# A change to a kernel

A Trainium2 kernel in Tile for eight cores. Each change is traced through the code before it is run; then its result is given, and at the end why.

## The inputs

From the reference program:

~~~python
kernel_name = 'mk_seq_postln_d1_jaxref_r4_a902ff'
_drawn_inputs = setup_float32
def setup_float32(seed: int=0):
    np.random.seed(seed)
    _w = jnp.asarray
    def _L0_attn_setup():
        import jax, jax.numpy as jnp
        import numpy as np
        DIM = 256
        N_HEADS = 16
        HEAD_DIM = DIM // N_HEADS
        SCALE = HEAD_DIM ** (-0.5)
        key = jax.random.key(0)
        k1, k2, k3 = jax.random.split(key, 3)
        x = jax.random.normal(k1, (4, 512, DIM), dtype=jnp.float32)
        w_qkv = jax.random.normal(k2, (DIM, 3 * DIM), dtype=jnp.float32) * DIM ** (-0.5)
        w_proj = jax.random.normal(k3, (DIM, DIM), dtype=jnp.float32) * DIM ** (-0.5)
        b_proj = jnp.zeros((DIM,), dtype=jnp.float32)
        return {'x': x, 'w_qkv': w_qkv, 'w_proj': w_proj, 'b_proj': b_proj}
    _L0_attn_in = _L0_attn_setup()
    def _L0_ffn_setup():
        import jax, jax.numpy as jnp
        import numpy as np
        B, C, D = (2, 512, 256)
        I = 512
        E, K = (8, 2)
        CF = 1.25
        key = jax.random.key(0)
        k1, k2, k3, k4 = jax.random.split(key, 4)
        scale = 0.02
        return {'hidden_states': jax.random.normal(k1, (B, C, D), jnp.float32), 'Wg': jax.random.normal(k2, (E, D), jnp.float32) * scale, 'W1': jax.random.normal(k3, (E, D, 2 * I), jnp.float32) * scale, 'W2': jax.random.normal(k4, (E, I, D), jnp.float32) * scale}
    _L0_ffn_in = _L0_ffn_setup()
    _d = {'L0_attn_x': _L0_attn_in['x'], 'L0_attn_w_qkv': _L0_attn_in['w_qkv'], 'L0_attn_w_proj': _L0_attn_in['w_proj'], 'L0_attn_b_proj': _L0_attn_in['b_proj'], 'L0_ffn_Wg': _L0_ffn_in['Wg'], 'L0_ffn_W1': _L0_ffn_in['W1'], 'L0_ffn_W2': _L0_ffn_in['W2']}
    _x0 = _d['L0_attn_x']
    _d['L0_attn_x'] = jax.random.normal(jax.random.fold_in(jax.random.key(0), 1), (32, 512, 256), dtype=_x0.dtype)
    del _x0
    return _d
def setup_float32(seed=0):
    import zlib
    import numpy as np
    out = dict(_drawn_inputs(seed))
    spreads = {'L0_attn_b_proj': (0.0, 0.1)}
    factors = {'L0_ffn_Wg': 3.652, 'L0_ffn_W1': 3.188, 'L0_ffn_W2': 3.181}
    for name, (base, spread) in spreads.items():
        noise = np.random.default_rng([zlib.crc32(name.encode()), seed]).standard_normal(out[name].shape)
        drawn = base * np.exp(spread * noise) if base else spread * noise
        out[name] = jnp.asarray(drawn.astype(out[name].dtype))
    for name, factor in factors.items():
        out[name] = (out[name] * factor).astype(out[name].dtype)
    return out
def setup_inputs():
    return {k: jnp.asarray(v).astype(jnp.bfloat16) for k, v in setup_float32(0).items()}
~~~

## The kernel

This version passes the check below.

~~~python
from concourse import mybir, bass
from concourse.bass import IndirectOffsetOnAxis
from concourse.ap import dram_disjoint_views
from concourse.libnrt import PhysicalAddress
from concourse.replica_groups import get_dma_mask_from_physical, logical_to_physical_core_id
BF = mybir.dt.bfloat16
F32 = mybir.dt.float32
I32 = mybir.dt.int32
U32 = mybir.dt.uint32
AF = mybir.ActivationFunctionType
ALU = mybir.AluOpType
AX = mybir.AxisListType
ET = mybir.EngineType
EPS = 1e-5
NB = 4
NT = 16
NU = 2
UOF = [0, 0, 0, 1]
UB0 = [UOF.index(u) for u in range(NU)]
UBL = [NB - 1 - UOF[::-1].index(u) for u in range(NU)]
UT0 = [4 * b for b in UB0]
UT = [4 * UOF.count(u) for u in range(NU)]
R = 128 * max(UT)
R1 = R + 128
NJ = [2 * n + 7 for n in UT]
NJM = max(NJ)
TRASH = 256 * max(UT)
W = 260
CAP = 5120
DEN_LO = 1e-24
DEN_HI = 1e33
HP = 400
SYNC = mybir.DependencyInfo(mybir.DependencyClass.Sync, mybir.DependencyReason.DATA)
NOSYNC = mybir.DependencyInfo(mybir.DependencyClass.NoSync, mybir.DependencyReason.DATA)
WHY = "the value is clamped or a count where it is made"
def input_shard_spec():
    return {"L0_attn_x": (("core_a", "core_b", "hbm"), None, None)}
def kernel(tc, ins, outs):
    nc = tc.nc
    x_d = ins["L0_attn_x"]
    wqkv_d = ins["L0_attn_w_qkv"]
    wp_d = ins["L0_attn_w_proj"]
    bp_d = ins["L0_attn_b_proj"]
    wg_d = ins["L0_ffn_Wg"]
    w1_d = ins["L0_ffn_W1"]
    w2_d = ins["L0_ffn_W2"]
    out = outs[0]
    from contextlib import ExitStack
    st = ExitStack()
    cp = st.enter_context(tc.sbuf_pool(name="const", bufs=1))
    ps = st.enter_context(tc.tile_pool(name="ps", bufs=1, space=bass.MemoryType.PSUM))
    dr = st.enter_context(tc.tile_pool(name="dr", bufs=1, space=bass.MemoryType.DRAM))
    def pm(shape, dt=F32):
        return ps.tile(shape, dt, tag="m", bufs=3, name="m")
    V, G, S, P = nc.vector, nc.gpsimd, nc.scalar, nc.tensor
    ident = cp.tile([128, 128], BF, name="ident")
    G.memset(ident[:], 0.0)
    G.affine_select(out=ident[:], in_=ident[:], compare_op=ALU.not_equal, fill=1.0, base=0,
                    pattern=[[-1, 128]], channel_multiplier=1)
    x_sb = [cp.tile([128, 4, 256], BF, name=f"x_sb{b}") for b in range(NB)]
    def load_x(b):
        nc.sync.dma_start(out=x_sb[b][:], in_=x_d[b].rearrange("(t p) d -> p t d", p=128))
    load_x(0)
    wq_raw = cp.tile([128, 2, 768], BF, name="wq_raw")
    nc.scalar.dma_start(out=wq_raw[:], in_=wqkv_d.rearrange("(c p) f -> p c f", p=128))
    for b in range(1, NB):
        load_x(b)
    wp_pad = cp.tile([128, 4, 264], BF, name="wp_pad")
    G.memset(wp_pad[:], 0.0)
    wp_v = wp_d.rearrange("(m q a p r) d -> p q r m a d", m=2, q=2, a=2, p=2)
    wg_raw = cp.tile([8, 256], BF, name="wg_raw")
    brow = cp.tile([1, 8], BF, name="brow")
    bias = cp.tile([128, 256], BF, name="bias")
    bT = cp.tile([128, 2], BF, name="bT")
    for j in range(4):
        for m in range(2):
            nc.sync.dma_start(out=wp_pad[32 * j:32 * j + 16, 2 * m:2 * m + 2, 0:256], in_=wp_v[j // 2][j % 2][:, m])
    nc.sync.dma_start(out=wg_raw[:], in_=wg_d[:, :])
    nc.sync.dma_start(out=bias[:], in_=bp_d[:].unsqueeze(0).to_broadcast([128, 256]))
    nc.sync.dma_start(out=bT[:], in_=bp_d.rearrange("(c p) -> p c", p=128))
    hrow = cp.tile([128, 4], F32, name="hrow")
    for a in range(4):
        V.tensor_reduce(hrow[:, a:a + 1], ident[:].rearrange("p (j a r) -> p j a r", a=4, r=16)[:, :, a, :],
                        axis=AX.XY, op=ALU.add)
    v_aug = [cp.tile([128, 4, 16, 32], BF, name=f"v_aug{b}") for b in range(2)]
    for b in range(2):
        G.memset(v_aug[b][:], 1.0)
    upper = cp.tile([128, 128], BF, name="upper")
    G.memset(upper[:], 0.0)
    G.affine_select(out=upper[:], in_=upper[:], compare_op=ALU.is_ge, fill=1.0, base=0,
                    pattern=[[-1, 128]], channel_multiplier=1)
    ones = cp.tile([128, 128], BF, name="ones")
    V.memset(ones[:], 1.0)
    it = cp.tile([128, 8], I32, name="it")
    G.iota(it[:], pattern=[[-1, 8]], base=8, channel_multiplier=0)
    w8 = cp.tile([128, 8], F32, name="w8")
    V.tensor_copy(w8[:], it[:])
    i8 = cp.tile([128, 8], F32, name="i8")
    V.tensor_scalar(i8[:], w8[:], -1.0, 8.0, op0=ALU.mult, op1=ALU.add)
    er = cp.tile([128, 8], F32, name="er")
    V.tensor_scalar(er[:], i8[:], float(R1), None, op0=ALU.mult)
    negh = cp.tile([128, 4], F32, name="negh")
    V.memset(negh[:], -0.5)
    itj = cp.tile([128, NJM], I32, name="itj")
    G.iota(itj[:], pattern=[[1, NJM]], base=0, channel_multiplier=0)
    jt = cp.tile([128, NJM], F32, name="jt")
    V.tensor_copy(jt[:], itj[:])
    itr = cp.tile([128, 8, 8], I32, name="itr")
    G.iota(itr[:], pattern=[[1, 8], [-1, 8]], base=0, channel_multiplier=0)
    tri = cp.tile([128, 8, 8], F32, name="tri")
    V.tensor_scalar(tri[:], itr[:], 0.0, None, op0=ALU.is_gt)
    reset = cp.tile([128, 8, 5], F32, name="reset")
    V.memset(reset[:], 1.0)
    V.memset(reset[:, :, 0:1], 0.0)
    zero = cp.tile([128, 15, W], BF, name="zero")
    V.memset(zero[:], 0.0)
    V.tensor_scalar(zero[:, :, 257], jt[:, 0:15], 16.0, float(TRASH), op0=ALU.mult, op1=ALU.add)
    xf = cp.tile([128, NT, W // 2], F32, name="xf")
    x1 = xf[:].bitcast(BF)
    itt = cp.tile([128, NT], I32, name="itt")
    for u in range(NU):
        G.iota(itt[:, UT0[u]:UT0[u] + UT[u]], pattern=[[256, UT[u]]], base=0, channel_multiplier=2)
    V.tensor_copy(xf[:, :, 128], itt[:])
    mv = cp.tile([128, NT, 2], F32, name="mv")
    rstd = cp.tile([128, NT], F32, name="rstd")
    lraw = cp.tile([128, NT, 8], F32, name="lraw")
    den = cp.tile([128, NB, 4, 16], F32, name="den")
    oh = [cp.tile([128, NT, 8], F32, name=f"oh{k}") for k in range(2)]
    dl = cp.tile([128, NT], F32, name="dl")
    slot = cp.tile([128, NT, 8], F32, name="slot")
    tidx = cp.tile([128, NT, 8], U32, name="tidx")
    tval = cp.tile([128, NT, 8], F32, name="tval")
    gt = [cp.tile([128, NT], F32, name=f"gt{k}") for k in range(2)]
    cum = [cp.tile([128, 8, 5], F32, name=f"cum{b}") for b in range(NB)]
    cnt = [c[:, :, 4] for c in cum]
    wreg = [cp.tile([1, NJ[u]], I32, name=f"wreg{u}") for u in range(NU)]
    rreg = [cp.tile([1, NJ[u]], I32, name=f"rreg{u}") for u in range(NU)]
    ej = [cp.tile([128, NJ[u]], F32, name=f"ej{u}") for u in range(NU)]
    wall = cp.tile([128, 8, 3072], BF, name="wall")
    wallf = wall[:].rearrange("p e f -> p (e f)")
    xs_d = [dr.tile([8 * R1 + 7 * 128, W], BF, name=f"xs_d{u}") for u in range(NU)]
    yt_d = [dr.tile([TRASH + 16 * 15, 256], BF, name=f"yt_d{u}") for u in range(NU)]
    for u in range(NU):
        nc.sync.dma_start(out=xs_d[u][8 * R1:, :].rearrange("(i p) d -> p i d", p=128), in_=zero[:, 8:15, :])
    xviews = [dram_disjoint_views(xs_d[u], 8) for u in range(NU)]
    wgT = cp.tile([128, 2, 8], BF, name="wgT")
    swg = cp.tile([128, 8], F32, name="swg")
    def setup_proj():
        for c in range(2):
            t = pm([128, 8], BF)
            P.transpose(t[:], wg_raw[:, 128 * c:128 * c + 128], ident[0:8, 0:8])
            V.tensor_copy(wgT[:, c, :], t[:])
        yield 500
        for g in range(4):
            t = pm([128, 2, 128], BF)
            for c in range(2):
                P.transpose(t[:, c, :], wp_pad[:, g, 128 * c:128 * c + 128], ident[:])
            wpT = ap.tile([128, 2, 128], BF, name="wpT", bufs=2)
            V.tensor_copy(wpT[:], t[:])
            yield 500
            t2 = pm([128, 8])
            for c in range(2):
                P.matmul(t2[:], lhsT=wpT[:, c, :], rhs=wgT[:, c, :], start=c == 0, stop=c == 1)
            V.tensor_copy(wp_pad[:, g, 256:264], t2[:])
        yield 500
        t = pm([1, 8])
        for c in range(2):
            P.matmul(t[:], lhsT=bT[:, c:c + 1], rhs=wgT[:, c, :], start=c == 0, stop=c == 1)
        V.tensor_copy(brow[:], t[:])
        t = pm([128, 8])
        for c in range(2):
            P.matmul(t[:], lhsT=ones[:], rhs=wgT[:, c, :], start=c == 0, stop=c == 1)
        V.tensor_scalar(swg[:], t[:], -1.0, None, op0=ALU.mult)
        yield 200
    def clear_xs(u, tag):
        er_ = rp.tile([1, 8], I32, name="crow", bufs=1)
        V.tensor_copy(er_[:], cnt[UBL[u]][0:1])
        yield
        rr = nc.values_load_multi_w_load_instructions(er_[:], engines=[ET.SP], min_val=0, max_val=8 * R1 - 128,
                                                      skip_runtime_bounds_check_because=WHY)[1]
        for e, r in enumerate(rr):
            i = nc.sync.dma_start(out=xviews[u][e][bass.ds(r, 128), :], in_=zero[:, e, :])
            tc.declare_no_dep(i.ins, group=f"scatter{u}{tag}", reason="no assignment has a slot there")
    def weights():
        for e in range(8):
            for c in range(2):
                yield wall[:, e, 1024 * c:1024 * c + 1024], w1_d[e][128 * c:128 * c + 128, :]
            yield wall[:, e, 2048:3072].rearrange("p (c d) -> p c d", c=4), w2_d[e].rearrange("(c p) d -> p c d", p=128)
    weight_pieces = list(weights())
    def load_weights(n=1):
        for dst, src in [weight_pieces.pop(0) for _ in range(min(n, len(weight_pieces)))]:
            i = G.dma_start(out=dst, in_=src)
            if "qk" in T:
                tc.add_manual_dep(i.ins, T["qk"].ins.name, SYNC, reason="small transfers stay quick")
    T = {"guard": False, "here": 0, "credit": 0}
    def few(n, g):
        return g if T["guard"] else n
    def prep_items(b):
        def xt():
            xT = ap.tile([128, 2, 512], BF, name="xT", bufs=few(3, 1))
            T["xT", b] = xT
            for c in range(2):
                t = pm([128, 512], BF)
                for k in range(4):
                    P.transpose(t[:, 128 * k:128 * k + 128], x_sb[b][:, k, 128 * c:128 * c + 128], ident[:])
                (S.copy if b == 0 and c else V.tensor_copy)(xT[:, c, :], t[:])
                yield 512
        def v(k):
            xT = T["xT", b]
            t = pm([128, 2, 256])
            for s in range(2):
                for c in range(2):
                    P.matmul(t[:, s, :], lhsT=xT[:, c, 128 * (k + s):128 * (k + s) + 128], rhs=wq_raw[:, c, 512:768],
                             start=c == 0, stop=c == 1)
                    yield 256
            V.tensor_copy(v_aug[b % 2][:, k:k + 2, :, 0:16], t[:].rearrange("p s (h r) -> p s h r", r=16))
        def q(m):
            if m == 0:
                T["q", b] = ap.tile([128, 2, 512], BF, name="q", bufs=2)
            t = pm([128, 512])
            for c in range(2):
                P.matmul(t[:], lhsT=wq_raw[:, c, 128 * m:128 * m + 128], rhs=T["xT", b][:, c, :], start=c == 0, stop=c == 1)
                yield 512
            V.tensor_copy(T["q", b][:, m, :], t[:])
        def k(m):
            if m == 0:
                T["k", b] = ap.tile([128, 8, 512], BF, name="k", bufs=2)
            t = pm([128, 512])
            for c in range(2):
                P.matmul(t[:], lhsT=wq_raw[:, c, 256 + 128 * m:384 + 128 * m], rhs=T["xT", b][:, c, :], start=c == 0, stop=c == 1)
                yield 512
            kf = ap.tile([128, 512], BF, name="kf", bufs=few(2, 1))
            (S.copy if b == 0 and m == 0 else V.tensor_copy)(kf[:], t[:])
            for a in range(4):
                (G if a > 1 and b % 2 else V).tensor_scalar(T["k", b][:, 4 * m + a, :], kf[:], hrow[:, a:a + 1], None, op0=ALU.mult)
        return dict(x=xt(), q0=q(0), k0=k(0), v0=v(0), v2=v(2), q1=q(1), k1=k(1))
    def prep_order(d):
        return [d[k] for k in ("x", "q0", "k0", "v0", "v2", "q1", "k1")]
    queue = []
    dq = []
    def need(*key):
        while not T.get(key):
            assert dq, key
            small()
    def small(n=1):
        while dq and n > 0:
            try:
                next(dq[0])
                n -= 1
            except StopIteration:
                dq.pop(0)
    def pump(cols):
        T["credit"] = min(T["credit"] + cols, cols)
        while queue and T["credit"] > 0:
            try:
                T["credit"] -= next(queue[0])
            except StopIteration:
                queue.pop(0)
    def drain():
        run(*queue)
        queue.clear()
        T["credit"] = 0
    def run(*gens):
        for g in gens:
            for _ in g:
                pass
    def prep_guard(b):
        xT = T["xT", b]
        indcol = ap.tile([128, 1], F32, name="indcol")
        V.tensor_reduce(indcol[:], ident[:].rearrange("p (j r) -> p j r", r=32)[:, :, 16], axis=AX.X, op=ALU.add)
        pads = []
        for i in range(2):
            dst = ap.tile([128, 8, 512], BF, name="k", bufs=2)
            for g in range(4):
                m, a = g // 2, g % 2
                w = ap.tile([128, 2, 4, 32], BF, name="wpad", bufs=1)
                V.memset(w[:], 0.0)
                for c in range(2):
                    for j in range(4):
                        h = 256 * i + 128 * m + 64 * (j % 2) + 32 * a + 16 * (j // 2)
                        V.tensor_copy(w[:, c, j, 0:16], wq_raw[:, c, h:h + 16])
                t = pm([128, 512])
                for c in range(2):
                    P.matmul(t[:], lhsT=w[:, c].rearrange("p j r -> p (j r)"), rhs=xT[:, c, :], start=c == 0, stop=c == 1)
                if i == 0:
                    V.tensor_copy(dst[:, g, :], t[:])
                else:
                    V.tensor_scalar(dst[:, g, :], t[:], indcol[:], None, op0=ALU.add)
            pads.append(dst)
        qT, kT = pads
        for qt in range(4):
            mx = ap.tile([128, 16], F32, name="mx", bufs=1)
            for h in range(16):
                g, j = h // 4, h % 4
                t = pm([128, 512])
                P.matmul(t[:], lhsT=qT[32 * j:32 * j + 32, g, 128 * qt:128 * qt + 128],
                         rhs=kT[32 * j:32 * j + 32, g, :], start=True, stop=True)
                V.tensor_reduce(mx[:, h:h + 1], t[:], axis=AX.X, op=ALU.max)
            mm = ap.tile([128, 16, 32], BF, name="mm", bufs=1)
            V.memset(mm[:], 0.0)
            V.tensor_scalar(mm[:, :, 16], mx[:], -1.0, None, op0=ALU.mult)
            t = pm([128, 4, 128], BF)
            for g in range(4):
                P.transpose(t[:, g, :], mm[:, 4 * g:4 * g + 4, :].rearrange("p j r -> p (j r)"), ident[:])
            V.tensor_tensor(qT[:, 0:4, 128 * qt:128 * qt + 128], qT[:, 0:4, 128 * qt:128 * qt + 128], t[:], op=ALU.add)
        T["q", b], T["k", b] = qT, kT
    def attention(b, plan, guard=False):
        pend = None
        def av_step(g, kc, es):
            if kc == 0:
                T["av"] = ps.tile([128, 512], F32, tag="av", bufs=1, name="av")
            av = T["av"]
            for j in range(4):
                P.matmul(av[32 * j:32 * j + 32, :], lhsT=v_aug[b % 2][:, kc, 8 * (g // 2) + 4 * (j % 2) + 2 * (g % 2) + j // 2, :],
                         rhs=es[j // 2][:, j % 2, :], start=kc == 0, stop=kc == 3)
            if kc == 3:
                a = ap.tile([128, 512], F32, name="avs", bufs=few(5, 3))
                V.tensor_copy(a[:], av[:])
                if guard:
                    run(normalise(b, g, a))
                else:
                    dq.insert(T["here"], normalise(b, g, a))
                    T["here"] += 1
        def normalise(b, g, a):
            rt, rf = [ap.tile([128, 512], F32, name="rf", bufs=few(3, 1)) for _ in range(2)]
            V.transpose(rt[:], a[:])
            yield
            V.tensor_copy(den[:, b, g, :], rt[:].rearrange("p (c r) -> p c r", r=32)[:, :, 16])
            rc = ap.tile([128, 16], F32, name="rc", bufs=2)
            V.reciprocal(rc[:], rt[:].rearrange("p (c r) -> p c r", r=32)[:, :, 16])
            V.transpose(rf[:].rearrange("p (c r) -> p c r", r=32), rc[:].unsqueeze(2).to_broadcast([128, 16, 32]))
            yield
            oT = ap.tile([128, 512], BF, name="oT", bufs=few(6, 4))
            (G if b < 2 else V).tensor_tensor(oT[:], a[:], rf[:], op=ALU.mult)
            T["oT", b, g] = oT
            if not guard:
                T["here"] -= 1
            yield
        steps = [(g, kc) for g in range(4) for kc in range(4)]
        def scores(g, kc, pr):
            if True:
                sc = ps.tile([128, 2, 512], F32, tag="sc", bufs=2, name="sc")
                for jj in range(2):
                    if guard:
                        rows, gq, gk = slice(32 * (2 * pr + jj), 32 * (2 * pr + jj) + 32), g, g
                    else:
                        rows, gq, gk = slice(64 * jj, 64 * jj + 64), g // 2, 2 * g + pr
                    T["qk"] = P.matmul(sc[:, jj, :], lhsT=T["k", b][rows, gk, 128 * kc:128 * kc + 128],
                             rhs=T["q", b][rows, gq, :], start=True, stop=True)
                e = ap.tile([128, 2, 512], BF, name="e", bufs=few(6, 4))
                S.activation(e[:], sc[:], AF.Exp, scale=0.25)
            return e
        for s, (g, kc) in enumerate(steps):
            for w in plan.get(s, []):
                if callable(w):
                    w()
                else:
                    queue.append(w)
            e0 = scores(g, kc, 0)
            pump(440)
            small(5 if b == NB - 1 else 2)
            e1 = scores(g, kc, 1)
            if pend:
                av_step(*pend)
            load_weights()
            pend = (g, kc, [e0, e1])
            pump(400)
            small(3 if b == NB - 1 else 1)
            if plan.get("drain") == s:
                drain()
        av_step(*pend)
    def tail_items(b, tag=""):
        def residual():
            xb = ap.tile([128, 4, 256], F32, name="xb", bufs=1)
            G.tensor_tensor(xb[:], x_sb[b][:], bias[:].unsqueeze(1).to_broadcast([128, 4, 256]), op=ALU.add)
            T["xb", b] = xb
            yield 0
        def proj(k):
            n = 4 * b + k
            xT = T["xT", b]
            y = pm([128, 264])
            for g in range(4):
                P.matmul(y[:], lhsT=T["oT", b, g][:, 128 * k:128 * k + 128], rhs=wp_pad[:, g, :], start=g == 0, stop=False)
                yield 264
            P.matmul(y[:, 256:264], lhsT=ones[0:1, :], rhs=brow[:], start=False, stop=False)
            for c in range(2):
                P.matmul(y[:, 256:264], lhsT=xT[:, c, 128 * k:128 * k + 128], rhs=wgT[:, c, :], start=False, stop=c == 1)
            yield 100
            z = ap.tile([128, 256], F32, name="z1", bufs=4)
            T["z1", n] = z
            V.tensor_tensor(z[:], y[:, 0:256], T["xb", b][:, k, :], op=ALU.add)
            V.tensor_copy(lraw[:, n, :], y[:, 256:264])
            if k == 3:
                dq.append(post(b, tag))
        return [residual()] + [proj(k) for k in range(4)]
    def post(b, tag):
        sl = slice(4 * b, 4 * b + 4)
        bn = rp.tile([128, 4, 6], F32, name="bn", bufs=2)
        for k in range(4):
            V.bn_stats(bn[:, k, :], T["z1", 4 * b + k][:])
            if k % 2:
                yield
        for k in range(4):
            V.bn_aggr(mv[:, 4 * b + k, :], bn[:, k, :])
        ve = rp.tile([128, 4], F32, name="ve", bufs=2)
        V.tensor_scalar(ve[:], mv[:, sl, 1], EPS, None, op0=ALU.add)
        G.tensor_tensor(rstd[:, sl], ve[:], negh[:], op=ALU.pow)
        yield
        for n in range(4 * b, 4 * b + 4):
            V.scalar_tensor_tensor(lraw[:, n, :], swg[:], mv[:, n, 0:1], lraw[:, n, :], op0=ALU.mult, op1=ALU.add)
        yield
        for n in range(4 * b, 4 * b + 4):
            V.max(tval[:, n, :], lraw[:, n, :])
        for n in range(4 * b, 4 * b + 4):
            V.max_index(tidx[:, n, :], tval[:, n, :], lraw[:, n, :])
        yield
        r = route(b, tag)
        for _ in range(2):
            next(r)
            yield
        for n in range(4 * b, 4 * b + 4):
            (G if b < 2 else V).tensor_scalar(x1[:, n, 0:256], T["z1", n][:], mv[:, n, 0:1], rstd[:, n:n + 1],
                                                    op0=ALU.subtract, op1=ALU.mult)
            if n % 2:
                yield
        yield from r
        if b == UBL[UOF[b]]:
            yield from table(UOF[b], tag)
    def bc(a, n=4):
        return a.unsqueeze(2).to_broadcast([128, n, 8])
    def bce(a, n=4):
        return a.unsqueeze(1).to_broadcast([128, n, 8])
    def t8(name, n=4):
        return rp.tile([128, n, 8], F32, name=name, bufs=1)
    def tn(name, n=4):
        return rp.tile([128, n], F32, name=name, bufs=1)
    def route(b, tag):
        u, sl = UOF[b], slice(4 * b, 4 * b + 4)
        first = b == UB0[u]
        V.tensor_copy(cum[b][:, :, 0], er[:] if first else cnt[b - 1])
        idx = rp.tile([128, 4, 2], F32, name="idx", bufs=1)
        V.tensor_copy(idx[:], tidx[:, sl, 0:2])
        V.tensor_copy(xf[:, sl, 129], tidx[:, sl, 0])
        for k in range(2):
            V.tensor_tensor(oh[k][:, sl, :], bce(i8[:]), bc(idx[:, :, k]), op=ALU.is_equal)
        yield
        sel = rp.tile([128, 4, 8], BF, name="sel", bufs=1)
        V.tensor_tensor(sel[:], oh[0][:, sl, :], oh[1][:, sl, :], op=ALU.add)
        V.tensor_tensor(dl[:, sl], tval[:, sl, 1], tval[:, sl, 0], op=ALU.subtract)
        for _ in range({1: 12, 2: 7}.get(b, 3)):
            yield
        pre = pm([128, 2, 4, 8])
        P.matmul(pre[:, 0].rearrange("p t e -> p (t e)"), lhsT=upper[:], rhs=sel[:].rearrange("p t e -> p (t e)"), start=True, stop=True)
        P.matmul(pre[:, 1].rearrange("p t e -> p (t e)"), lhsT=ones[:], rhs=sel[:].rearrange("p t e -> p (t e)"), start=True, stop=True)
        yield
        c5 = rp.tile([128, 8, 5], F32, name="c5", bufs=1)
        V.tensor_copy(c5[:, :, 0], cum[b][:, :, 0])
        V.tensor_copy(c5[:, :, 1:5], pre[:, 1].rearrange("p t e -> p e t"))
        V.tensor_tensor_scan(cum[b][:].rearrange("p e t -> p (e t)"), reset[:].rearrange("p e t -> p (e t)"),
                             c5[:].rearrange("p e t -> p (e t)"), 0.0, op0=ALU.mult, op1=ALU.add)
        V.tensor_tensor(slot[:, sl, :], cum[b][:, :, 0:4].rearrange("p e t -> p t e"), pre[:, 0], op=ALU.add)
        yield
        slots = []
        ws = [t8(f"w{k}") for k in range(2)]
        sfs = [tn(f"sf{k}") for k in range(2)]
        for k in range(2):
            V.tensor_tensor(ws[k][:], slot[:, sl, :], oh[k][:, sl, :], op=ALU.mult)
        yield
        for k in range(2):
            V.tensor_reduce(sfs[k][:], ws[k][:], axis=AX.X, op=ALU.add)
        yield
        for k in range(2):
            si = rp.tile([128, 4], U32, name=f"si{k}", bufs=2)
            V.tensor_copy(si[:], sfs[k][:])
            slots.append(si)
        for n in range(4):
            for k in range(2):
                i = G.indirect_dma_start(out=xs_d[u][:, :], out_offset=IndirectOffsetOnAxis(ap=slots[k][:, n:n + 1], axis=0),
                                         in_=x1[:, 4 * b + n, :], in_offset=None)
                key = f"scatter{u}{tag}"
                tc.declare_no_dep(i.ins, group=key, reason="every assignment has a slot of its own")
                tc.add_to_no_dep_group(key, i.ins)
    def soft():
        V.tensor_tensor(dl[:], dl[:], rstd[:], op=ALU.mult)
        yield
        yield
        th = rp.tile([128, NT], F32, name="th", bufs=1)
        S.activation(th[:], dl[:], AF.Tanh, scale=-0.5)
        for _ in range(3):
            yield
        V.tensor_scalar(gt[0][:], th[:], 0.5, 0.5, op0=ALU.mult, op1=ALU.add)
        V.tensor_scalar(gt[1][:], th[:], -0.5, 0.5, op0=ALU.mult, op1=ALU.add)
    def table(u, tag=""):
        yield from clear_xs(u, tag)
        ti = rp.tile([128, 8], I32, name="ti", bufs=1)
        V.scalar_tensor_tensor(ti[:], cnt[UBL[u]], 127.0, er[:], op0=ALU.add, op1=ALU.subtract)
        V.tensor_scalar(ti[:], ti[:], 7, None, op0=ALU.arith_shift_right)
        tf = rp.tile([128, 8], F32, name="tf", bufs=1)
        V.tensor_copy(tf[:], ti[:])
        tcum = rp.tile([128, 8], F32, name="tcum", bufs=1)
        V.tensor_tensor_scan(tcum[:], ones[:, 0:8], tf[:], 0.0, op0=ALU.mult, op1=ALU.add)
        yield
        n = NJ[u]
        ge = rp.tile([128, NJM, 8], F32, name="ge", bufs=1)[:, 0:n, :]
        V.tensor_tensor(ge, tcum[:].unsqueeze(1).to_broadcast([128, n, 8]),
                        jt[:, 0:n].unsqueeze(2).to_broadcast([128, n, 8]), op=ALU.is_le)
        ef = rp.tile([1, NJM], F32, name="ef", bufs=1)[:, 0:n]
        V.tensor_reduce(ej[u][:], ge, axis=AX.X, op=ALU.add)
        yield
        V.tensor_copy(ef, ej[u][0:1, :])
        V.tensor_scalar(ej[u][:], ej[u][:], 7.0, None, op0=ALU.min)
        V.tensor_scalar(wreg[u][:], ej[u][0:1, :], 3072.0, None, op0=ALU.mult)
        V.tensor_tensor(ge[0:1], ge[0:1], tf[0:1, :].unsqueeze(1).to_broadcast([1, n, 8]), op=ALU.mult)
        yield
        bf = rp.tile([1, NJM], F32, name="bf", bufs=1)[:, 0:n]
        V.tensor_reduce(bf, ge[0:1], axis=AX.X, op=ALU.add)
        V.tensor_tensor(bf, jt[0:1, 0:n], bf, op=ALU.subtract)
        V.tensor_scalar(bf, bf, 128.0, None, op0=ALU.mult)
        yield
        V.scalar_tensor_tensor(bf, ef, float(R1), bf, op0=ALU.mult, op1=ALU.add)
        V.tensor_copy(rreg[u][:], bf)
        T["table", u] = True
        yield
    def regs(t, j0, n, eng, hi):
        return nc.values_load_multi_w_load_instructions(t[0:1, j0:j0 + n], engines=[eng], min_val=0, max_val=hi,
                                                        skip_runtime_bounds_check_because=WHY)[1]
    def moe_regs(u):
        pe, sp = [], []
        for j0 in range(0, NJ[u], 8):
            n = min(8, NJ[u] - j0)
            pe.extend(regs(wreg[u], j0, n, ET.PE, 7 * 3072))
            sp.extend(regs(rreg[u], j0, n, ET.SP, 8 * R1 + 6 * 128))
        return pe, sp
    def moe0(u, j, rg):
        xg = rp.tile([128, W // 2], F32, name="xg", bufs=16)
        nc.sync.dma_start(out=xg[:].bitcast(BF), in_=xs_d[u][bass.ds(rg[1][j], 128), :])
        T["xg", u, j] = xg
    def moe1a(u, j):
        xg = T.pop(("xg", u, j))
        xb = xg[:].bitcast(BF)
        t = pm([128, 2, 128], BF)
        for c in range(2):
            P.transpose(t[:, c, :], xb[:, 128 * c:128 * c + 128], ident[:])
        xgT = rp.tile([128, 2, 128], BF, name="xgT", bufs=4)
        S.copy(xgT[:], t[:])
        T["xgT", u, j] = xgT
        di = rp.tile([128, 1], U32, name="di", bufs=8)
        V.scalar_tensor_tensor(di[:], xg[:, 129:130], ej[u][:, j:j + 1], xg[:, 128:129], op0=ALU.not_equal, op1=ALU.add)
        T["di", u, j] = di
    def moe1b(u, j, rg):
        pe, xgT = rg[0], T["xgT", u, j]
        h = ps.tile([128, 2, 512], F32, tag="sc", bufs=2, name="h")
        for i in range(2):
            for c in range(2):
                P.matmul(h[:, i, :], lhsT=xgT[:, c, :], rhs=wallf[:, bass.ds(pe[j] + (c * 1024 + i * 512), 512)],
                         start=c == 0, stop=c == 1)
        gl = rp.tile([128, 512], BF, name="gl", bufs=2)
        S.activation(gl[:], h[:, 0, :], AF.Gelu)
        hm = rp.tile([128, 512], BF, name="hm", bufs=3)
        V.tensor_tensor(hm[:], gl[:], h[:, 1, :], op=ALU.mult)
        T["hm", u, j] = hm
    def moe2a(u, j):
        t = pm([128, 4, 128], BF)
        for c in range(4):
            P.transpose(t[:, c, :], T["hm", u, j][:, 128 * c:128 * c + 128], ident[:])
        hT = rp.tile([128, 4, 128], BF, name="hT", bufs=3)
        S.copy(hT[:], t[:])
        T["hT", u, j] = hT
    def moe2b(u, j, rg):
        pe, hT = rg[0], T["hT", u, j]
        y = pm([128, 256])
        for c in range(4):
            P.matmul(y[:], lhsT=hT[:, c, :], rhs=wallf[:, bass.ds(pe[j] + (2048 + c * 256), 256)],
                     start=c == 0, stop=c == 3)
        ysb = rp.tile([128, 256], BF, name="ysb", bufs=6)
        S.copy(ysb[:], y[:])
        i = G.indirect_dma_start(out=yt_d[u][:, :], out_offset=IndirectOffsetOnAxis(ap=T["di", u, j][:], axis=0),
                                 in_=ysb[:], in_offset=None)
        key = f"result{u}{T['guard']}"
        tc.declare_no_dep(i.ins, group=key, reason="every assignment has a row of its own; the spare rows are not read")
        tc.add_to_no_dep_group(key, i.ins)
    def pipeline(work, rg, at={}, rate=1):
        done = [0, 0]
        def ahead(k, n):
            while done[k] < min(n, len(work)):
                u, j = work[done[k]]
                if u not in rg:
                    break
                if k == 1:
                    moe1a(u, j)
                elif ("xg", u, j) not in T:
                    moe0(u, j, rg[u])
                done[k] += 1
        ahead(0, 5)
        ahead(1, 2)
        for i in range(len(work) + 2):
            for f in at.get(i, []):
                f()
            if i < len(work):
                ahead(0, i + (6 if work[i][0] < NU - 1 else 14))
                ahead(1, i + 2)
                moe1b(*work[i], rg[work[i][0]])
            small(rate)
            if 1 <= i <= len(work):
                moe2a(*work[i - 1])
            small(rate)
            if i >= 2:
                moe2b(*work[i - 2], rg[work[i - 2][0]])
    rp = st.enter_context(tc.sbuf_pool(name="rp", bufs=1))
    man = st.enter_context(tc.manual_schedule(engines={ET.PE, ET.SP, ET.DVE, ET.Activation, ET.Pool}))
    mp = st.enter_context(tc.sbuf_pool(name="mp", bufs=1))
    ax = ExitStack()
    ap = ax.enter_context(tc.sbuf_pool(name="ap", bufs=1))
    pr = [prep_items(b) for b in range(NB)]
    tails = [tail_items(b) for b in range(NB)]
    rg = {}
    def names(b, *keys):
        return [pr[b][k] for k in keys]
    def front(*gens):
        return lambda: queue.__setitem__(slice(0, 0), list(gens))
    def plan(**kw):
        return {int(k[1:]) if k[0] == "w" else k: v for k, v in kw.items()}
    def settle(b):
        run(*prep_order(pr[b]))
    def rg0():
        need("table", 0)
        rg[0] = moe_regs(0)
    run(*names(0, "x", "q0", "k0"))
    attention(0, plan(w0=names(0, "v0", "v2"), drain=0, w1=names(0, "q1", "k1"), w3=[setup_proj()],
                      w6=list(prep_order(pr[1]))))
    settle(1)
    attention(1, plan(w0=prep_order(pr[2]), w1=[front(tails[0][0])], w4=[front(*tails[0][1:])]))
    settle(2)
    attention(2, plan(w0=prep_order(pr[3]), w1=[front(tails[1][0])], w4=[front(*tails[1][1:])]))
    settle(3)
    attention(3, plan(w0=[front(tails[2][0])], w2=[front(*tails[2][1:])], w11=[tails[3][0]], w15=[rg0, lambda: [moe0(0, j, rg[0]) for j in range(5)]]))
    bad = cp.tile([128, 1], BF, name="bad")
    def in_range():
        b1 = rp.tile([128, 2], F32, name="b1")
        dall = den[:].rearrange("p b g f -> p (b g f)")
        V.tensor_reduce(b1[:, 0:1], dall, axis=AX.X, op=ALU.max)
        V.tensor_reduce(b1[:, 1:2], dall, axis=AX.X, op=ALU.min)
        yield
        b2 = rp.tile([128, 2], F32, name="b2")
        V.tensor_scalar(b2[:, 0:1], b1[:, 0:1], DEN_HI, None, op0=ALU.is_gt)
        V.tensor_scalar(b2[:, 1:2], b1[:, 1:2], DEN_LO, None, op0=ALU.is_lt)
        V.tensor_tensor(bad[:], b2[:, 0:1], b2[:, 1:2], op=ALU.add)
        yield
        yield
        yield
        yield
        fp = pm([128, 1])
        P.matmul(fp[:], lhsT=ones[:], rhs=bad[:], start=True, stop=True)
        yield
        V.tensor_copy(ctot[:, 8:9], fp[:])
    call = mp.tile([128, 8, 9], F32, name="call")
    ctot = mp.tile([128, 9], F32, name="ctot")
    prev = mp.tile([128, NU, 8], F32, name="prev")
    def exchange():
        V.tensor_tensor(ctot[:, 0:8], cnt[UBL[0]], cnt[UBL[1]], op=ALU.add)
        with tc.collective(replica_groups=[list(range(8))], shared_outs=[call[:]], sems=1) as cc:
            (recv,) = cc.sems
            inc = cc.remote_dma_broadcast_einops(call[:], ctot[:], remote_sem=recv, repeat="R p f -> S p R f")
            cc.wait_inc(recv, inc, acquire=[call[:]])
        for _ in range(8):
            yield
        pid = V.partition_id()
        lower = mp.tile([128, 8, 8], F32, name="lower")
        V.scalar_tensor_tensor(call[:, :, 0:8], er[:].unsqueeze(1).to_broadcast([128, 8, 8]), -2.0, call[:, :, 0:8],
                               op0=ALU.mult, op1=ALU.add)
        V.tensor_tensor(lower[:], call[:, :, 0:8].rearrange("p r e -> p e r"),
                        tri[:, bass.ds(pid, 1), :].to_broadcast([128, 8, 8]), op=ALU.mult)
        V.tensor_reduce(prev[:, 0, :], lower[:], axis=AX.X, op=ALU.add)
        V.tensor_tensor(prev[:, 0, :], prev[:, 0, :], er[:], op=ALU.subtract)
        V.tensor_tensor(prev[:, 1, :], prev[:, 0, :], cnt[UBL[0]], op=ALU.add)
        V.tensor_tensor(prev[:, 1, :], prev[:, 1, :], er[:], op=ALU.subtract)
        yield
    def gates(u):
        sl = slice(UT0[u], UT0[u] + UT[u])
        kp = mp.tile([128, max(UT), 8], F32, name="kp", bufs=1)[:, 0:UT[u], :]
        V.tensor_tensor(kp, slot[:, sl, :], bce(prev[:, u, :], UT[u]), op=ALU.add)
        V.tensor_scalar(kp, kp, float(CAP), None, op0=ALU.is_lt)
        for k in range(2):
            w = mp.tile([128, max(UT), 8], F32, name="gw", bufs=1)[:, 0:UT[u], :]
            V.tensor_tensor(w, kp, oh[k][:, sl, :], op=ALU.mult)
            sf = mp.tile([128, max(UT)], F32, name="gsf", bufs=2)[:, 0:UT[u]]
            V.tensor_reduce(sf, w, axis=AX.X, op=ALU.add)
            V.tensor_tensor(gt[k][:, sl], gt[k][:, sl], sf, op=ALU.mult)
            yield
    fin = mp.tile([128, NT, 256], BF, name="fin")
    def gather(u, n0, w, eng=nc.sync):
        r = ep.tile([128, 4, 2, 256], BF, name="r", bufs=3)
        eng.dma_start(out=r[:, 0:w], in_=yt_d[u][256 * n0:256 * (n0 + w), :].rearrange("(n p k) d -> p n k d", p=128, k=2))
        for i in range(w):
            T["r", u, n0 + i] = r[:, i]
    def ship(cc, ev, pieces, eng, dma):
        t0 = pieces[0][0]
        outv = out.rearrange("(r b) (t p) d -> p (b t) r d", b=4, p=128)
        for arm in tc.SwitchCoreId(eng, n=256):
            r, base = arm.logical % 8, arm.logical - arm.logical % 8
            phys = [logical_to_physical_core_id(base + i, arm.node_id_4) for i in range(8)]
            to = PhysicalAddress.from_phys(phys[0], node_id=arm.node_id_4)
            masks = [0] + [get_dma_mask_from_physical(phys[i], phys[0]) for i in range(1, 8)]
            assert phys[r] == arm.pa.phys
            if r == 0:
                cc.wait_entry_barrier(synchronizes=[ev[:]])
            for t, w, sem in pieces:
                if r:
                    cc.remote_dma(ev[:, r, t - t0:t - t0 + w, :].rearrange("p t d -> p (t d)"),
                                  fin[:, t:t + w, :].rearrange("p t d -> p (t d)"), remote_sem=sem,
                                  pid=to.pnc, routing_id=to.rid, dma_engine_mask=masks[r])
                else:
                    dma(out=outv[:, t:t + w, 0, :], in_=fin[:, t:t + w, :])
                    cc.wait_inc(sem, sum(bin(m).count("1") for m in masks), acquire=[ev[:, :, t - t0:t - t0 + w, :]])
                    for i in range(w):
                        dma(out=outv[:, t + i, 1:8, :], in_=ev[:, 1:8, t - t0 + i, :])
    def rg1():
        need("table", 1)
        rg[1] = moe_regs(1)
    def later():
        yield from in_range()
        yield from soft()
        yield from exchange()
        for u in range(NU):
            yield from gates(u)
        T["gates",] = True
    def tail3():
        need("oT", 3, 3)
        run(*tails[3][1:])
        dq.append(later())
    ex = ExitStack()
    ep = None
    def ship_first(q):
        ev = T["ev"][q]
        with tc.collective(replica_groups=[list(range(8))], shared_outs=[ev[:]], sems=2, stream=f"first{q}") as cc:
            ship(cc, ev, [(4 * q + 2 * i, 2, cc.sems[i]) for i in range(2)], [ET.Pool, ET.SP], nc.sync.dma_start)
    def ship_again(q):
        ev = ep.tile([128, 8, 1024], BF, name="ev", bufs=2)
        with tc.collective(replica_groups=[list(range(8))], shared_outs=[ev[:]], sems=1) as cc:
            (recv,) = cc.sems
            inc = cc.remote_dma_broadcast_einops(ev[:], fin[:, 4 * q:4 * q + 4, :].rearrange("p t d -> p (t d)"),
                                                 remote_sem=recv, repeat="R p f -> S p R f")
            cc.wait_inc(recv, inc, acquire=[ev[:]])
        for r in range(8):
            nc.sync.dma_start(out=out[4 * r + q].rearrange("(t p) d -> p t d", p=128),
                              in_=ev[:, r, :].rearrange("p (t d) -> p t d", t=4))
    def first_part():
        nonlocal ep
        need("gates")
        ax.close()
        ep = ex.enter_context(tc.sbuf_pool(name="ep", bufs=1))
        T["ev"] = [ep.tile([128, 8, 4, 256], BF, name=f"ev{i}") for i in range(UT[0] // 4)]
        for n0 in range(0, UT[0], 4):
            gather(0, n0, 4)
    gf = mp.tile([1, 1], F32, name="gf")
    fi = mp.tile([1, 1], I32, name="fi")
    def out_of_range():
        V.tensor_reduce(gf[:], call[0:1, :, 8], axis=AX.X, op=ALU.add)
        V.tensor_copy(fi[:], gf[:])
    C = {}
    warm = mp.tile([128, 1], F32, name="warm")
    def sums(u, i, w=4):
        q, k = (u, i // w), i % w
        if k == 0:
            C[q] = mp.tile([128, 4, 2], F32, name="mv2", bufs=4)[:, 0:w, :], []
        m, zs = C[q]
        r, n = T["r", u, i], UT0[u] + i
        z = ep.tile([128, 256], F32, name="z", bufs=10)
        V.scalar_tensor_tensor(z[:], r[:, 0], gt[0][:, n:n + 1], x1[:, n, 0:256], op0=ALU.mult, op1=ALU.add)
        V.scalar_tensor_tensor(z[:], r[:, 1], gt[1][:, n:n + 1], z[:], op0=ALU.mult, op1=ALU.add)
        bn = mp.tile([128, 6], F32, name="bn2", bufs=4)
        V.bn_stats(bn[:], z[:])
        V.bn_aggr(m[:, k, :], bn[:])
        zs.append(z)
        if k == w - 1:
            rr2 = mp.tile([128, 4], F32, name="rr2", bufs=4)[:, 0:w]
            V.tensor_scalar(rr2, m[:, :, 1], EPS, None, op0=ALU.add)
            C[q] += (rr2,)
    def last_sums(q):
        ii = [2 * q, 2 * q + 1]
        zs = [ep.tile([128, 256], F32, name="z", bufs=10) for _ in ii]
        m = mp.tile([128, 4, 2], F32, name="mv2", bufs=4)[:, 0:2, :]
        rr2 = mp.tile([128, 4], F32, name="rr2", bufs=4)[:, 0:2]
        bn = [mp.tile([128, 6], F32, name="bn2", bufs=4) for _ in ii]
        for k, i in enumerate(ii):
            n = UT0[1] + i
            V.scalar_tensor_tensor(zs[k][:], T["r", 1, i][:, 0], gt[0][:, n:n + 1], x1[:, n, 0:256], op0=ALU.mult, op1=ALU.add)
        for k, i in enumerate(ii):
            n = UT0[1] + i
            V.scalar_tensor_tensor(zs[k][:], T["r", 1, i][:, 1], gt[1][:, n:n + 1], zs[k][:], op0=ALU.mult, op1=ALU.add)
        yield
        for k in range(2):
            V.bn_stats(bn[k][:], zs[k][:])
        for k in range(2):
            V.bn_aggr(m[:, k, :], bn[k][:])
        V.tensor_scalar(rr2, m[:, :, 1], EPS, None, op0=ALU.add)
        C[1, q] = (m, zs, rr2)
    def scale(u, q):
        rr2 = C[u, q][2]
        G.tensor_tensor(rr2, rr2, negh[:, 0:len(C[u, q][1])], op=ALU.pow)
    def offset(u, q):
        m, _, rr2 = C[u, q]
        nm = mp.tile([128, 4], F32, name="nm", bufs=4)[:, 0:len(C[u, q][1])]
        V.scalar_tensor_tensor(nm, m[:, :, 0], -1.0, rr2, op0=ALU.mult, op1=ALU.mult)
        C[u, q] += (nm,)
    def norm(u, q, eng):
        m, zs, rr2 = C[u, q][:3]
        for k in range(len(zs)):
            o = fin[:, UT0[u] + len(zs) * q + k, :]
            if eng is S:
                S.activation(o, zs[k][:], AF.Identity, scale=rr2[:, k:k + 1], bias=C[u, q][3][:, k:k + 1])
            else:
                eng.tensor_scalar(o, zs[k][:], m[:, k, 0:1], rr2[:, k:k + 1], op0=ALU.subtract, op1=ALU.mult)
    drain()
    work = [(u, j) for u in range(NU) for j in range(NJ[u])]
    n = NJ[0]
    at = {}
    def on(i, f, *a):
        at.setdefault(i, []).append(lambda: f(*a))
    on(4, tail3)
    on(n - 6, rg1)
    on(n + 2, first_part)
    on(n + 3, out_of_range)
    for i in range(UT[0]):
        on(n + 5 + (i // 2 if i < 4 else i - 2), sums, 0, i)
    for q in range(3):
        on(n + 6 + 4 * q, scale, 0, q)
        on(n + 7 + 4 * q, offset, 0, q)
        on(n + 8 + 4 * q, norm, 0, q, S)
        if q < 2:
            on(n + 8 + 4 * q, ship_first, q)
    pipeline(work, rg, at)
    small(1 << 20)
    ship_first(2)
    for k in range(0, UT[1], 2):
        gather(1, k, 2, nc.gpsimd)
    S.activation(warm[:], negh[:, 0:1], AF.Sqrt, scale=-1.0)
    a, b2 = last_sums(0), last_sums(1)
    run(a)
    S.activation(C[1, 0][2], C[1, 0][2], AF.Sqrt)
    next(b2)
    V.reciprocal(C[1, 0][2], C[1, 0][2])
    offset(1, 0)
    norm(1, 0, S)
    run(b2)
    S.activation(C[1, 1][2], C[1, 1][2], AF.Sqrt)
    V.reciprocal(C[1, 1][2], C[1, 1][2])
    norm(1, 1, V)
    ev = T["ev"][0]
    with tc.collective(replica_groups=[list(range(8))], shared_outs=[ev[:]], sems=UT[1], stream="second") as cc:
        ship(cc, ev, [(UT0[1] + i, 1, cc.sems[i]) for i in range(UT[1])], [ET.Pool, ET.SP], nc.sync.dma_start)
    ex.close()
    _, (flag,) = nc.values_load_multi_w_load_instructions(fi[:], min_val=0, max_val=1024, skip_runtime_bounds_check_because=WHY)
    with tc.If(flag > 0):
        T["guard"] = True
        with tc.sbuf_pool(name="apx", bufs=1) as ap:
            for b in range(NB):
                d = prep_items(b)
                run(d["x"], d["v0"], d["v2"])
                prep_guard(b)
                attention(b, {}, True)
                run(*tail_items(b, "x"))
                small(1 << 20)
        rgx = {u: moe_regs(u) for u in range(NU)}
        pipeline(work, rgx)
        run(soft(), exchange())
        for u in range(NU):
            run(gates(u))
        with tc.sbuf_pool(name="ey", bufs=1) as ep:
            for u in range(NU):
                for k in range(0, UT[u], 4):
                    gather(u, k, 4)
                    for i in range(k, k + 4):
                        sums(u, i)
                    scale(u, k // 4)
                    norm(u, k // 4, V)
            for q in range(NB):
                ship_again(q)
    st.close()
~~~

## The check

Each version is built for the chip and then run in the instruction-level simulator with its race detector on. The run must end, and the outputs must be finite and agree with the reference within bounds. A version can fail by a data race, a semaphore race, a deadlock, NaN or inf, wrong values, a read of memory that it has not written, or a refusal by the build. The simulator fills memory that was never written with NaN and refuses most reads of bytes that still belong to an earlier tile. Tile gives a tile its slot at its first write; tiles of one tag take their slots in the order in which the code first writes them, while other ready work may be reordered; a deadlock over slots is found when the kernel is built. The race detector takes semaphore waits and drains, with what follows from them, as order. Queue order serves between TensorE's matmuls and transposes, except in the row-tile case below; on another engine it does not order a compute instruction's write after an earlier compute instruction's read, whatever the distance. It also counts as data races, when nothing orders them, two engines on one PSUM bank and 32-partition quadrant, reads included; two matmuls from different row tiles of one tiling mode into one bank and quadrant; and two Pool instructions in which different Q7 cores both read or both write the same 16 partitions, the cores being counted from each operand's start partition. A wait on an engine's compute instruction covers its earlier compute instructions. Most reads of SBUF or PSUM bytes last written under another tensor's name are refused, padding included.

## Change 1, to the kernel above

~~~diff
--- before.py
+++ after.py
@@ -776,21 +776,26 @@
             rr2 = mp.tile([128, 4], F32, name="rr2", bufs=4)[:, 0:w]
             V.tensor_scalar(rr2, m[:, :, 1], EPS, None, op0=ALU.add)
             C[q] += (rr2,)
+    def diagonals():
+        for i in range(UT[1]):
+            n = UT0[1] + i
+            T["dg", i] = ep.tile([128, 2, 128], BF, name="dg", bufs=UT[1])
+            for k in range(2):
+                V.tensor_scalar(T["dg", i][:, k, :], ident[:], gt[k][:, n:n + 1], None, op0=ALU.mult)
     def last_sums(q):
         ii = [2 * q, 2 * q + 1]
-        zs = [ep.tile([128, 256], F32, name="z", bufs=10) for _ in ii]
+        zs = [pm([128, 256]) for _ in ii]
         m = mp.tile([128, 4, 2], F32, name="mv2", bufs=4)[:, 0:2, :]
         rr2 = mp.tile([128, 4], F32, name="rr2", bufs=4)[:, 0:2]
         bn = [mp.tile([128, 6], F32, name="bn2", bufs=4) for _ in ii]
-        for k, i in enumerate(ii):
-            n = UT0[1] + i
-            V.scalar_tensor_tensor(zs[k][:], T["r", 1, i][:, 0], gt[0][:, n:n + 1], x1[:, n, 0:256], op0=ALU.mult, op1=ALU.add)
-        for k, i in enumerate(ii):
-            n = UT0[1] + i
-            V.scalar_tensor_tensor(zs[k][:], T["r", 1, i][:, 1], gt[1][:, n:n + 1], zs[k][:], op0=ALU.mult, op1=ALU.add)
-        yield
+        for z, i in zip(zs, ii):
+            P.matmul(z[:], lhsT=ident[:], rhs=x1[:, UT0[1] + i, 0:256], start=True, stop=False)
+        for z, i in zip(zs, ii):
+            for k in range(2):
+                P.matmul(z[:], lhsT=T["dg", i][:, k, :], rhs=T["r", 1, i][:, k], start=False, stop=k == 1)
         for k in range(2):
             V.bn_stats(bn[k][:], zs[k][:])
+        yield
         for k in range(2):
             V.bn_aggr(m[:, k, :], bn[k][:])
         V.tensor_scalar(rr2, m[:, :, 1], EPS, None, op0=ALU.add)
@@ -826,11 +831,12 @@
     for q in range(3):
         on(n + 6 + 4 * q, scale, 0, q)
         on(n + 7 + 4 * q, offset, 0, q)
-        on(n + 8 + 4 * q, norm, 0, q, S)
+        on(n + 8 + 4 * q, norm, 0, q, S if q < 2 else V)
         if q < 2:
             on(n + 8 + 4 * q, ship_first, q)
     pipeline(work, rg, at)
     small(1 << 20)
+    diagonals()
     ship_first(2)
     for k in range(0, UT[1], 2):
         gather(1, k, 2, nc.gpsimd)
~~~

### Trace

1. The diff, hunk by hunk.
   - Hunk 1a adds `diagonals()`: four tiles `dg` `[128, 2, 128]` BF from `ep`, `bufs=UT[1]` = 4, each written by two `V.tensor_scalar` from `ident` and `gt[k]`.
   - Hunk 1b, in `last_sums`: `zs` moves from `ep` tag `z` (SBUF, bufs 10) to `pm([128, 256])`, which is PSUM tag `m`, bufs 3. Four `V.scalar_tensor_tensor` become six `P.matmul`. `yield` moves from before the `bn_stats` pair to after it.
   - Hunk 2a: `norm(0, 2)` goes to VectorE instead of ScalarE.
   - Hunk 2b: `diagonals()` is called after `small(1 << 20)` and before `ship_first(2)`.

2. `diagonals`. UOF = [0, 0, 0, 1] gives UB0 = [0, 3], UT0 = [0, 12], UT = [12, 4]. For i = 0, n = 12; for i = 1, n = 13; for i = 3, n = 15. `gt[k]` is `[128, 16]`, so `gt[k][:, n:n + 1]` is in bounds, an fp32 `[128, 1]` scalar. Who writes it before? `soft` writes `gt`, and `gates(1)` multiplies columns 12 to 15; both run inside `later()`, and `first_part` does `need("gates")` inside the pipeline, before this call. `ep` has been opened there too, and `nonlocal ep` rebinds the name that `diagonals` reads. With bufs 4 and four tiles, no `dg` slot is reused. The growth is 4 × 512 B = 2 KiB per partition, small. Both SBUF operands of the `tensor_scalar` start at partition 0. This one closes.

3. The arithmetic. The old z was `r0*g0 + r1*g1 + x1`. The new one is `ident.T @ x1`, then `dg[:, 0].T @ r[:, 0]` and `dg[:, 1].T @ r[:, 1]` added. A diagonal is its own transpose, so each row p is scaled by its own gate. The operands are bf16 on both sides; a gate rounded to bf16 errs by about 2^-9 relative, the size of rounding already present in `r`. The sums stay fp32 in PSUM. Values hold.

4. Accumulation flags. Could the interleaved groups clear each other? z0 gets `start=True`, z1 gets `start=True`, then z0 twice, then z1 twice. `[128, 256]` F32 is 1 KiB, padded to one bank, so the two are in different banks. The Trainium skill's PSUM page says `first_mm` clears the bits of one 2 KiB bank only, so z0's bits survive z1's start. Closed.

5. Operand legality. TensorE reads `ident`, `x1` (a bf16 view of `xf`, written by VectorE or Pool through that same tensor), `dg` and `r`, all in SBUF. VectorE's `bn_stats` and ScalarE's `activation` each read one PSUM tensor, which the PSUM page allows; `norm(1, 1, V)` reads one PSUM input with `[128, 1]` SBUF scalars. No Pool instruction touches `zs`: `scale` is not called for unit 1. Legal.

6. Hunk 2a. `norm(0, 2, V)` takes the `else` branch: subtract `m[:, k, 0:1]`, multiply by `rr2`. The `rr2` holds var + EPS to the power -0.5 from `scale(0, 2)`, registered at n + 14, before n + 16. The `nm` from `offset(0, 2)` goes unread. `ship_first(2)` follows in code and reads `fin`, a tracked tile. No fault.

7. Slots of tag `m`. PSUM is 8 banks: `sc` takes 2 × 2, `av` 1, `m` 3; all 8 are used. Last users of `m` before the ending: `moe2a` and `moe2b`, whose tiles are released once `S.copy` has read them, and `in_range`'s `fp`. So three slots come free with no dependence on later code. Now the ending in code order:
   - `run(a)`: a.z0 and a.z1 are first written, taking two of the three slots. Their `bn_stats`, `bn_aggr` and the EPS add follow, then `S.activation(..., AF.Sqrt)` on `C[1, 0][2]`.
   - `next(b2)`: b2.z0 is first written and takes the third slot. b2.z1 is first written next and finds no free slot.
   
   Which tile has to go? The oldest is a.z0, and a.z1 is the other of the two. Neither has had its last reader yet: `norm(1, 0, S)` reads `zs[k][:]` for k = 0 and k = 1, and it is printed after `next(b2)`.

8. Is that only a wait, or a cycle? What `next(b2)` puts in each queue before it returns, now that `yield` stands after `bn_stats`:
   - PE: matmul into b2.z0, matmul into b2.z1 (start), two more into z0, two into z1.
   - DVE: `bn_stats` of b2.z0, `bn_stats` of b2.z1.
   
   The code after it puts on DVE `V.reciprocal(C[1, 0][2], ...)`, then `offset(1, 0)`, and on ScalarE `norm(1, 0, S)`.
   
   Chain of waits, one by one:
   - PE's first write of b2.z1 waits for a.z0 to be released, that is for ScalarE's `norm(1, 0, S)`, k = 0.
   - That activation takes `scale=rr2[:, k:k + 1]`, made by `V.reciprocal`, and `bias=C[q][3]`, made by `offset(1, 0)` on DVE.
   - Both stand on DVE behind `bn_stats` of b2.z1.
   - That `bn_stats` reads b2.z1 and waits for its matmuls on PE.
   
   The ring is PE → ScalarE → DVE → PE.

9. Could the scheduler break the ring by moving the reciprocal forward? All of this stands inside `tc.manual_schedule(engines={ET.PE, ET.SP, ET.DVE, ET.Activation, ET.Pool})`, entered before the attention phase and closed only by `st.close()`. The named engines include DVE, PE and Activation, so each keeps the order written. The skill's VectorE queue is strict FIFO, so the chip does not reorder it either. Even PE alone stalls in order: b2.z0's two gate matmuls follow the blocked z1 matmul, so `bn_stats` of b2.z0 stalls as well.

10. Would the old placing have had the ring? There `zs` were SBUF tiles of tag `z` with bufs 10, and `next(b2)` ran only elementwise work into free slots; the sums of unit 0 were already consumed. The ring comes from four PSUM tiles against three slots, with the fourth read on DVE ahead of the release's producer. No later call rescues it: `run(b2)` comes after `norm(1, 0, S)`.

11. The guard branch uses `sums`, not `last_sums`, with `z` still in `ep`; it is not altered. No further fault appears in the other hunks.

12. Weighing: legality, values, accumulation bits and the `dg` tiles hold. The slot cycle over tag `m` does not depend on timing: the fourth tile's first write needs a release that depends on DVE work queued behind a read of that same tile. The forecast is a deadlock over slots, found when the kernel is built.

Verdict before the run: it deadlocks (chance of passing: 5 in 100).

### Result

The version deadlocked.

~~~text
concourse.bass_interp.DeadlockException: Deadlock detected!
Tile m_6442 (needed by I-6448, InstMatmult from kernel.py::792) is waiting for a slot of tag 'm' (without tag= or offset=, a tile's tag is its name) of pool 'ps' (bufs=3); all of that tag's slots are held by m_6423, m_6424, m_6441.
If the tiles on a line above must be live at the same time, raise bufs= for their tag or give some of them another tag.
Core 0, ins I-6449, InstMatmult from kernel.py::795 deadlocked waiting for instruction I-6448, InstMatmult from kernel.py::792 to start in instruction I-6449
Core 0, ins I-6450, InstMatmult from kernel.py::795 deadlocked waiting for instruction I-6449, InstMatmult from kernel.py::795 to start in instruction I-6450
Core 0, ins I-6451, InstMatmult from kernel.py::795 deadlocked waiting for instruction I-6448, InstMatmult from kernel.py::792 to start in instruction I-6451
Core 0, ins I-6451, InstMatmult from kernel.py::795 deadlocked waiting for instruction I-6450, InstMatmult from kernel.py::795 to start in instruction I-6451
Core 0, ins I-6453, InstBNStats from kernel.py::797 deadlocked waiting for instruction I-6450, InstMatmult from kernel.py::795 to complete in instruction I-6453
Core 0, ins I-6454, InstBNStats from kernel.py::797 deadlocked waiting for instruction I-6452, InstMatmult from kernel.py::795 to complete in instruction I-6454
Core 0, ins I-6454, InstBNStats from kernel.py::797 deadlocked waiting for instruction I-6453, InstBNStats from kernel.py::797 to start in instruction I-6454
Core 0, ins I-6455, InstReciprocal from kernel.py::848 deadlocked waiting for instruction I-6454, InstBNStats from kernel.py::797 to start in instruction I-6455
Core 0, ins I-6457, InstTensorScalarPtr from kernel.py::809 deadlocked waiting for instruction I-6455, InstReciprocal f
~~~

## Trying a fix

Steps 7 and 8 found it. The holders m_6423, m_6424, m_6441 fit a.z0, a.z1 and b2.z0; m_6442 fits b2.z1, whose start is I-6448. I-6454 and I-6455 are the BNStats and Reciprocal of the ring; the message is cut after that.

~~~diff
--- before.py
+++ after.py
@@ -785,5 +785,6 @@
     def last_sums(q):
         ii = [2 * q, 2 * q + 1]
-        zs = [pm([128, 256]) for _ in ii]
+        zt = ps.tile([128, 2, 512], F32, tag="sc", bufs=2, name="zt")
+        zs = [zt[:, k, 0:256] for k in range(2)]
         m = mp.tile([128, 4, 2], F32, name="mv2", bufs=4)[:, 0:2, :]
         rr2 = mp.tile([128, 4], F32, name="rr2", bufs=4)[:, 0:2]
~~~

Each pair takes one two-bank slot of tag sc. Two pairs fit its two slots, whose earlier h tiles need only reads already queued, so no sum waits for norm(1, 0, S). Each z keeps a bank, so starts and readers stay apart; PSUM remains at eight banks. The guard branch reuses the slots after norm(1, 1, V). SBUF growth from dg, the bf16 gates and a hidden fault in the shipping order remain the risks. Chance of passing: 87 in 100.

The patched version passed the check.

The run confirms, in the simulator and not on a chip, that two slots of tag `sc` carry both pairs of sums, and the SBUF growth, the bf16 gates and the shipping order named as risks raised nothing in the check. The patch cures the fault and gives up nothing of the change: matmuls, `dg` tiles and the moved `yield` stay. The printed code shows no second place to mend. One passing run does not prove each hunk alone. The message is cut one line later than said above: its last line has I-6457, the instruction of `offset(1, 0)`, waiting for I-6455. The wait for ScalarE's `norm(1, 0, S)`, which would release a slot, is not printed and is read from the code.

## Why change 1 failed

The deciding rule comes from the code and the message: a tile's first write must not need a slot whose release depends on work that stands, in an engine order held as written, behind a use of that same tile. Before the change the sums lay in SBUF tag `z` with `bufs=10`, and `next(b2)` stopped before its `bn_stats`, so the reciprocal stood ahead of them on DVE.

On a chip. The build stops while the instructions are being ordered, so no program exists and nothing reaches a chip.

The trace in hindsight. The forecast was right, and steps 7 and 8 decided it; their count of slots and their ring hold. Two asides are inexact: step 5 says that `scale` is not called for unit 1, but the guard branch calls it for both units (it touches no `zs`), and step 7 counts `in_range`'s `fp` among the last users of `m`, though many later tiles of the pipeline follow it. Neither bears on the forecast.

Step 9 rested partly on a guess, that `manual_schedule` keeps "the order written"; the message's lines that wait for an earlier instruction "to start" support it on PE and DVE. The doubts closed in steps 2 to 6, on gates, `dg` and accumulation flags, were not settled by the first result, as the build stopped first. The patched version, which keeps all of that except the tile behind `zs`, bears them out in the simulator only.

To carry over. When temporaries move to a tag with fewer slots, or their readers move in the order, count the tiles live at once across interleaved generators. Then check whether the release that the next tile needs depends on work queued behind a use of the tile that waits for the slot.
